# A change to a kernel

A Trainium2 kernel in raw Bass. Each change is traced through the code before it is run; then its result is given, and at the end why.

## The kernel

This version passes the check below. Parts that the changes do not touch are left out, as marked.

~~~python
from contextlib import ExitStack
import math
import concourse.bass as bass
from concourse import mybir
F32 = mybir.dt.float32
I32 = mybir.dt.int32
BF16 = mybir.dt.bfloat16
ALU = mybir.AluOpType
ACT = mybir.ActivationFunctionType
AX_X = mybir.AxisListType.X
P = 128
BATCH, NIMG, NTXT, DIM = 8, 512, 128, 192
NTOK = NIMG + NTXT
TPB = NTOK // P
TILES = BATCH * TPB
TAIL = DIM - P
# ... lines 17 to 20 left out
HALF = 256
# ... lines 22 to 25 left out
INNER = HEADS * DH
# ... lines 27 to 34 left out
def tokenizer(nc, x, txt, bands, tok_w, h, ident, staging, later_weights):
    PAIRS = BANDS // 2
    NS = COORDS // TAIL
    STEPS = 2 * PAIRS
    RING = 2
    with ExitStack() as ctx:
        def sb(name, shape, dt):
            return ctx.enter_context(nc.sbuf_tensor(name, shape, dt))
        def sem(name):
            return ctx.enter_context(nc.semaphore(name))
# ... lines 45 to 52 left out
        xt = sb("xt", [P, 2, NS, HALF], F32)
        near = sb("near", [P, NS, HALF], I32)
        feat = sb("feat", [P, RING, 2 * NS, HALF], F32)
        low = sb("f_low", [P, RING, 2 * NS, HALF], BF16)
        acc = ctx.enter_context(nc.psum_tensor("acc", [P, 2, 2, 512], F32))
        def high(r):
            return feat[:, r].bitcast(BF16)[:, :, 1::2]
        x_in = [sem(f"x_in{i}") for i in range(2)]
# ... lines 61 to 69 left out
        FIRST = ((0, 0), (1, 0), (0, 1), (0, 2), (1, 1), (1, 2))
        LATER = tuple((u, i) for u in range(2) for i in range(PAIRS))
        def at(b, p):
# ... lines 73 to 84 left out
        with nc.Block() as block:
            @block.sync
            def _(sp):
# ... lines 88 to 128 left out
            def _(pe):
# ... lines 130 to 165 left out
            def _(act):
# ... lines 167 to 216 left out
            def _(dve):
                def reduce(b, p):
# ... lines 219 to 227 left out
                    nc.vector.scalar_tensor_tensor(
# ... lines 229 to 231 left out
                        op0=ALU.mult, op1=ALU.subtract).then_inc(reduced, 1)
# ... lines 233 to 236 left out
                def lows(b, p):
# ... lines 238 to 242 left out
                    nc.vector.tensor_tensor(low[:, r], feat[:, r], high(r), ALU.subtract).then_inc(low_ready, 1)
# ... lines 244 to 247 left out
                def batch(b):
                    for p in range(STEPS):
                        if new_pair(b, p):
                            i = at(b, p)[1]
                            for part in range(2):
                                slots = slice(part * NS, (part + 1) * NS)
                                dve.wait_ge(w_hi_ready, 2 * i + part + 1)
                                nc.vector.tensor_tensor(w_b[:, i, slots, DIM:2 * DIM], w_f[i][:, slots],
                                                        w_b[:, i, slots, 0:DIM], ALU.subtract).then_inc(w_lo_ready, 1)
# ... lines 257 to 273 left out
            def _(pool):
                nc.gpsimd.memset(ident[:, :], 0.0).then_inc(zeroed, 1)
# ... lines 276 to 282 stand in the diff
        def sem(name):
            return ctx.enter_context(nc.semaphore(name))
# ... lines 285 to 289 left out
        ps_f = ctx.enter_context(nc.psum_tensor("ps_f", [P, 4, 512], F32))
        wt_in, bias_in, wo_in, small_in = (sem(n) for n in ("wt_in", "bias_in", "wo_in", "small_in"))
        halved, folded, fold_hi, fold_lo = sem("halved"), sem("folded"), sem("fold_hi"), sem("fold_lo")
        kv_hi_done, kv_lo_done, wo_hi_done, wo_lo_done = (sem(n) for n in (
            "kv_hi_done", "kv_lo_done", "wo_hi_done", "wo_lo_done"))
        bias_hi, bias_split, bias_lo, signs_done = sem("bias_hi"), sem("bias_split"), sem("bias_lo"), sem("signs_done")
        bn_done, mean_done, var_done, rstd_done = sem("bn_done"), sem("mean_done"), sem("var_done"), sem("rstd_done")
# ... lines 297 to 308 stand in the diff
                    for sign in range(2):
                        act.dma_start(w[n][:, sign, :], a[n]).then_inc(small_in, 16)
# ... lines 311 to 314 left out
                for u in range(PAIRS):
                    act.wait_ge(folded, u + 1)
                    nc.scalar.activation(w['q_hi'][:, :, u * P:(u + 1) * P],
                                         ps_f[:, u % 4, 0:2 * P].rearrange("p (n c) -> p n c", n=2),
                                         ACT.Copy).then_inc(fold_hi, 1)
                    if u == 2:
                        nc.scalar.activation(w['kv_hi'], kv_f, ACT.Copy).then_inc(kv_hi_done, 1)
                    if u == 8:
                        act.wait_ge(bias_in, 16)
                        nc.scalar.activation(w['q_lo'][TAIL:P, 1, :], bias[TAIL:P, :], ACT.Copy).then_inc(bias_hi, 1)
                    if u == 14:
                        act.wait_ge(bias_split, 1)
                        nc.scalar.activation(
# ... lines 328 to 333 stand in the diff
                act.wait_ge(small_in, 16 * 8)
            @block.gpsimd
            def _(pool):
                def rstd(k):
                    n = slice(k * PART, (k + 1) * PART)
                    pool.wait_ge(mean_done, (k + 1) * PART)
                    nc.gpsimd.tensor_tensor(stats[:, n, 1], stats[:, n, 1], eps, ALU.add).then_inc(var_done, 1)
                    pool.wait_ge(var_done, k + 1)
                    nc.gpsimd.tensor_tensor(stats[:, n, 1], stats[:, n, 1], w['half'][:, 0:PART],
                                            ALU.pow).then_inc(rstd_done, 1)
                PART = 8
                eps = w['eps'][:, 0:PART]
                nc.gpsimd.memset(w['half'][:, :], -0.5).then_inc(halved, 1)
                nc.gpsimd.memset(w['eps'][:, :], LN_EPS).then_inc(eps_set, 1)
                pool.wait_ge(halved, 1)
                pool.wait_ge(eps_set, 1)
                pool.wait_ge(kv_hi_done, 1)
                nc.gpsimd.tensor_tensor(w['kv_lo'], kv_f, w['kv_hi'], ALU.subtract).then_inc(kv_lo_done, 1)
# ... lines 352 to 354 left out
                nc.gpsimd.tensor_tensor(w['wo_lo'][:, :, :], wo_f[:, :, :], w['wo_hi'][:, :, :],
                                        ALU.subtract).then_inc(wo_lo_done, 1)
                for k in range(2, TILES // PART):
                    rstd(k)
                pool.wait_ge(rstd_done, TILES // PART)
            @block.tensor
            def _(pe):
# ... lines 362 to 370 left out
            def _(dve):
                def row_stats(n):
# ... lines 373 to 376 left out
                    for k in range(n, n + 2):
                        dve.wait_ge(bn_done, k + 1)
                        nc.vector.bn_aggr(stats[:, k, :], bn[:, k % 4, :]).then_inc(mean_done, 1)
                for n in range(0, 8, 2):
                    row_stats(n)
                for u in range(PAIRS):
                    dve.wait_ge(fold_hi, u + 1)
                    cols = slice(u * P, (u + 1) * P)
                    src = ps_f[:, u % 4, 0:2 * P].rearrange("p (n c) -> p n c", n=2)
                    nc.vector.tensor_tensor(w['q_lo'][:, 0, cols], src[:, 0], w['q_hi'][:, 0, cols], ALU.subtract)
                    nc.vector.tensor_tensor(w['q_lo'][0:TAIL, 1, cols], src[0:TAIL, 1], w['q_hi'][0:TAIL, 1, cols],
# ... lines 388 to 393 stand in the diff
                                   for v in (bias[:, :], w['q_lo'][:, 1, :]))
                        nc.vector.tensor_tensor(bias_rest[LOW:LOW + 1], next(of_head), next(of_head),
                                                ALU.subtract).then_inc(bias_split, 1)
                dve.wait_ge(small_in, 16 * 8)
# ... lines 398 to 404 stand in the diff
    PER_BATCH = WF_CHUNKS // BATCH
    KBUF = (0, 1, 2, 0, 1, 2, 0, 1, 2, 3)
    with ExitStack() as ctx:
        def sb(name, shape, dt):
# ... lines 409 to 418 stand in the diff
        v_hi = sb("v_hi", [P, 4, HH, KVW], BF16)
# ... lines 420 to 437 stand in the diff
            return (b if isinstance(b, int) else b[1]) % 2
        def last_of(b):
            return b - 1 if isinstance(b, int) else (b[0], b[1] - 1)
# ... lines 441 to 446 left out
        with nc.Block() as block:
            @block.sync
            def _(sp):
                def load(c):
                    k = c % PER_BATCH % 2
                    if c >= 2:
# ... lines 453 to 496 stand in the diff
                    for s in (kpos_lo_ready, kneg_lo_ready, v_hi_ready, v_lo_ready):
                        pe.wait_ge(s, 2 * (TPB * b + t) + hf + 1)
# ... lines 499 to 516 left out
                all_batches(pe, batch)
                for hf in range(2):
                    accumulate(BATCH - 1, TPB - 1, hf, False)
# ... lines 520 to 534 stand in the diff
                    if not (early and 2 * t + hf < 3):
                        act.wait_ge(summed, 2 * n + hf - 2)
                    src = ps_p[:, hf, 0, 0:HC].rearrange("p (h d) -> p h d", h=HH)
                    nc.scalar.activation(kf[:, m, :, 0, :], src, ACT.Relu)
                    nc.scalar.activation(kf[:, m, :, 1, :], src, ACT.Relu, scale=-1.0).then_inc(kf_ready, 1)
                    nc.scalar.activation(v_hi[:, m, :, 0:DH], ps_p[:, hf, 1, 0:HC].rearrange("p (h d) -> p h d", h=HH),
                                         ACT.Copy).then_inc(v_hi_ready, 1)
                def store_kv(of, hf):
                    b = number(of)
                    act.wait_ge(summed, 2 * TPB * b + 2 * (TPB - 1) + hf + 1)
                    nc.scalar.activation(kv_hi[:, b, hf * HH:(hf + 1) * HH, :],
                                         ps_kv[:, side(of), hf, 0:HH * KVW].rearrange("p (h d) -> p h d", h=HH),
                                         ACT.Copy).then_inc(kv_hi_ready, 1)
                def batch(of, first, last):
                    b = number(of)
                    for t in range(TPB):
                        n = TPB * b + t
                        key_features(n, t, 0, first)
# ... lines 553 to 583 stand in the diff
                    if not (early and 2 * t + hf < 3):
                        dve.wait_ge(summed, 2 * n + hf - 2)
                    nc.vector.tensor_tensor(kf_lo[:, m, :, 1, :], kf[:, m, :, 1, :], kf_hi[:, m, :, 1, :],
                                            ALU.subtract).then_inc(kneg_lo_ready, 1)
                    dve.wait_ge(v_hi_ready, 2 * n + hf + 1)
                    nc.vector.tensor_tensor(v_lo[:, m, :, 0:DH], ps_p[:, hf, 1, 0:HC].rearrange("p (h d) -> p h d", h=HH),
                                            v_hi[:, m, :, 0:DH], ALU.subtract).then_inc(v_lo_ready, 1)
                def store_kv(of, hf):
                    b = number(of)
                    dve.wait_ge(kv_hi_ready, 2 * b + hf + 1)
                    nc.vector.tensor_tensor(kv_lo[:, b, hf * HH:(hf + 1) * HH, :],
                                            ps_kv[:, side(of), hf, 0:HH * KVW].rearrange("p (h d) -> p h d", h=HH),
                                            kv_hi[:, b, hf * HH:(hf + 1) * HH, :],
                                            ALU.subtract).then_inc(kv_lo_ready, 1)
                def batch(of, first, last):
                    b = number(of)
                    for t in range(TPB):
                        n = TPB * b + t
                        halves(n, t, 0, first)
# ... lines 603 to 627 stand in the diff
            @block.gpsimd
            def _(pool):
                def batch(b, first):
                    for t in range(TPB):
                        n = TPB * b + t
                        for hf in range(2):
# ... lines 634 to 637 left out
                            nc.gpsimd.tensor_tensor(kf_lo[:, m, :, 0, :], kf[:, m, :, 0, :], kf_hi[:, m, :, 0, :],
                                                    ALU.subtract).then_inc(kpos_lo_ready, 1)
                            if t < PER_BATCH:
                                c = PER_BATCH * b + t
                                cols = slice(hf * HC, (hf + 1) * HC)
                                pool.wait_ge(wf_hi_ready, c + 1)
                                last = nc.gpsimd.tensor_tensor(w['wf_lo'][:, c, cols], wf_f[:, t % 2, cols],
                                                               w['wf_hi'][:, c, cols], ALU.subtract)
                                if hf == 1:
                                    last.then_inc(wf_lo_ready, 1)
                batch(0, True)
                with pool.Fori(1, BATCH) as b:
# ... lines 650 to 658 stand in the diff
    for name, shape in (('sl', (4, NP_)), ('sl_sq', (4, NP_)), ('wd', (2, EXPERTS, HID)), ('wu', (2, DIM)),
                        ('mask', (2, P)), ('own', (P,))):
        size = math.prod(shape)
        flat = big[:, at:at + size]
# ... lines 663 to 666 left out
        ex[name] = flat
        at += size
    return ex
def row_factors(nc, dve, ex, n, sem, base):
    root, fac = ex['root'], ex['fac']
    nc.vector.scalar_tensor_tensor(out=fac[:, n], in0=root[:, 0, n], scalar=DIM ** 0.5, in1=root[:, 1, n],
                                   op0=ALU.mult, op1=ALU.mult).then_inc(sem, 1)
    dve.wait_ge(sem, base + 1)
    nc.vector.tensor_scalar(fac[:, n], fac[:, n], L2_EPS, None, ALU.add).then_inc(sem, 1)
    dve.wait_ge(sem, base + 2)
    nc.vector.reciprocal(fac[:, n], fac[:, n]).then_inc(sem, 1)
    dve.wait_ge(sem, base + 3)
    nc.vector.tensor_tensor(fac[:, n], fac[:, n], root[:, 0, n], ALU.mult).then_inc(sem, 1)
    dve.wait_ge(sem, base + 4)
    nc.vector.scalar_tensor_tensor(out=ex['shift'][:, n], in0=ex['st'][:, n, 0], scalar=-1.0, in1=fac[:, n],
                                   op0=ALU.mult, op1=ALU.mult).then_inc(sem, 1)
def attend(nc, a, ex, w, x_kept, shared, kv_hi, kv_lo, h, ident):
# ... lines 684 to 686 left out
    NO = GH // OCT
    OC = OCT * DH
    FC = INNER // P
    HC = INNER // 2
    RING = 3
    with ExitStack() as ctx:
        def sb(name, shape, dt):
            return ctx.enter_context(nc.sbuf_tensor(name, shape, dt))
        def sem(name):
            return ctx.enter_context(nc.semaphore(name))
# ... lines 697 to 702 left out
        x = flat[:, RING * OC + INNER + OC:].bitcast(BF16).rearrange("p (k n) -> p k n", k=4)
# ... lines 704 to 716 left out
        yst = sb("y_stats", [P, 2], F32)
        ps_a = ctx.enter_context(nc.psum_tensor("ps_a", [P, 3, 512], F32))
# ... lines 719 to 725 stand in the diff
                 "y_turned ys_done ys_lo_done out_proj h_part h_done "
                 "ex_zero ex_const ex_in ex_bn ex_aggr ex_kept ex_var ex_root ex_steps").split()
        s = {n: sem("at_" + n) for n in names}
        turned = [sem(f"at_o_turned{n}") for n in range(2)]
# ... lines 730 to 732 left out
        class Tile:
            def __init__(self, t):
                self.t = t
                self.real = not isinstance(t, int) or 0 <= t < TILES
# ... lines 737 to 746 left out
        def count(tile, k, n):
            return n * tile.t + k + 1
# ... lines 749 to 782 left out
        def free_bank(eng, tile, use):
            k = USES.index(use)
            while True:
# ... lines 786 to 788 left out
                if isinstance(tile.t, int) and tile.t < -1:
                    return
                of, readers = read_after(tile, USES[k])
                if of.real:
                    for name, unit_, n in readers:
                        eng.wait_ge(s[name], count(of, unit_, n))
                    return
        KEPT = TPB * (BATCH - 1)
# ... lines 797 to 804 stand in the diff
                                        (slice(TAIL, P), 2, a['slots'][0:TAIL, 1]),
                                        (slice(TAIL, P), 3, a['slots'][0:TAIL, 0])):
                    sp.dma_start(sl[rows, k, :], source).then_inc(s["ex_in"], 16)
                sp.dma_start(wd[:, 0], a['w_down'][:, 0]).then_inc(s["ex_in"], 16)
                sp.dma_start(wd[0:TAIL, 1], a['w_down'][0:TAIL, 1]).then_inc(s["ex_in"], 16)
                sp.dma_start(wd[TAIL:TAIL + 1, 1], a['b_down'].rearrange("h n -> n h").unsqueeze(0),
# ... lines 811 to 816 left out
                for lo, hi, k in ((0, P, 0), (P, DIM, 1)):
                    sp.dma_start(wu[TAIL:TAIL + EXPERTS, 1, lo:hi],
# ... lines 819 to 822 left out
                def turn_outputs(tile, j):
                    sp.wait_ge(s["o_lo_done"], count(tile, j, NO))
                    if (n := earlier(tile, j, NO, 2)) is not None:
# ... lines 826 to 834 stand in the diff
                            load_x(t + 1)
                        turn_outputs(Tile(t), j)
            @block.tensor
# ... lines 838 to 844 stand in the diff
                    nc.tensor.matmul(out, x[:, 0], w['q_hi'][:, 0, cols], start=True, stop=False)
                    nc.tensor.matmul(out, x[:, 0], w['q_lo'][:, 0, cols], start=False, stop=False)
                    nc.tensor.matmul(out, x[:, 2], w['q_hi'][:, 0, cols], start=False, stop=False)
                    nc.tensor.matmul(out, x[:, 1], w['q_hi'][:, 1, cols], start=False, stop=False)
                    nc.tensor.matmul(out, x[:, 3], w['q_lo'][:, 1, cols], start=False,
                                     stop=True).then_inc(s["queries"], 1)
                def turn_octet(tile, j):
                    pe.wait_ge(s["q_scaled"], count(tile, j, NO))
                    if (n := earlier(tile, 2 * j, 2 * NO, 1)) is not None:
                        pe.wait_ge(s["phi_done"], n)
                    for i in range(PAIRS):
                        last = nc.tensor.transpose(
                            ps_t[:, i * P:(i + 1) * P],
                            z[:, j % 2, 2 * i:2 * i + 2].rearrange("p h d -> p (h d)"), ident[:, :])
                    last.then_inc(s["q_turned"], 1)
                def attend_octet(tile, j):
# ... lines 861 to 863 left out
                    for n in range(OCT):
                        if n % PAIRS == 0:
                            pe.wait_ge(s["phi_lo_done"], count(tile, 2 * j + n // PAIRS, 2 * NO))
# ... lines 867 to 876 left out
                def fuse(tile, j):
                    pe.wait_ge(turned[j % 2], 16 * count(tile, j // 2, NO // 2))
# ... lines 879 to 889 left out
                def turn_y(tile, n, use_tile):
                    pe.wait_ge(s["y_norm"], count(tile, 0, 1))
# ... lines 892 to 927 left out
            def _(act):
                def gelu(tile, j):
                    act.wait_ge(s["queries"], count(tile, j, NO))
# ... lines 931 to 983 left out
            def _(dve):
# ... lines 985 to 1051 left out
                    nc.vector.tensor_copy(ex['st'][:, tile.t, :], ex['now'][:, :]).then_inc(s["ex_kept"], 1)
# ... lines 1053 to 1124 left out
            def _(pool):
# ... lines 1126 to 1130 left out
                    nc.gpsimd.tensor_tensor(ssq[:, j % 2], ssq[:, j % 2], w['half'][:, 0:OCT],
                                            ALU.pow).then_inc(s["q_rstd"], 1)
# ... lines 1133 to 1139 left out
                def rstd_y(tile):
                    pool.wait_ge(s["y_aggr"], count(tile, 0, 1))
                    nc.gpsimd.tensor_tensor(yst[:, 1:2], yst[:, 1:2], w['eps'][:, 0:1], ALU.add).then_inc(s["y_var"], 1)
                    pool.wait_ge(s["y_var"], count(tile, 0, 1))
                    nc.gpsimd.tensor_tensor(yst[:, 1:2], yst[:, 1:2], w['half'][:, 0:1], ALU.pow).then_inc(s["y_rstd"], 1)
                def low_ys(tile):
                    pool.wait_ge(s["ys_done"], count(tile, 1, 2))
                    if (n := earlier(tile, 0, 1, 1)) is not None:
                        pool.wait_ge(s["out_proj"], n)
                    nc.gpsimd.tensor_tensor(ys_lo[:, :], ys, ys_hi, ALU.subtract).then_inc(s["ys_lo_done"], 1)
                def row_roots():
                    n = slice(0, KEPT)
                    var, root, half = ex['st'][:, n, 1], ex['root'], ex['half']
                    pool.wait_ge(s["ex_kept"], KEPT + 1)
                    nc.gpsimd.tensor_tensor(root[:, 0, n], var, ex['eps'][:, n], ALU.add).then_inc(s["ex_var"], 1)
                    nc.gpsimd.tensor_tensor(root[:, 1, n], var, half[:, 1, n], ALU.pow).then_inc(s["ex_root"], 1)
                    pool.wait_ge(s["ex_var"], 1)
                    nc.gpsimd.tensor_tensor(root[:, 0, n], root[:, 0, n], half[:, 0, n], ALU.pow).then_inc(s["ex_root"], 1)
                    norms = ex['sl_n'][:, :, :].rearrange("p k q -> p (k q)")
                    pool.wait_ge(s["ex_steps"], 2)
                    nc.gpsimd.tensor_tensor(norms, norms, half[:, 1, 0:4 * SLOTP], ALU.pow).then_inc(s["ex_root"], 1)
# ... lines 1161 to 1178 left out
                def slot(tile, j):
# ... lines 1180 to 1184 left out
                    if j == 4 and tile.prev().real:
                        rstd_y(tile.prev())
                    if j == 0 and tile.prev().prev().real:
# ... lines 1188 to 1193 stand in the diff
                low_ys(Tile(TILES - 1))
def soft_experts(nc, ex, out, h, ident):
    GROUPS = 2
    GB = BATCH // GROUPS
# ... lines 1198 to 1205 left out
    with ExitStack() as ctx:
        def sb(name, shape, dt=F32):
            return ctx.enter_context(nc.sbuf_tensor(name, shape, dt))
        def sem(name):
            return ctx.enter_context(nc.semaphore("ff_" + name))
        st, root, fac, shift, sl = (ex[n] for n in ("st", "root", "fac", "shift", "sl"))
        bn = sb("bn4", [P, 6])
        warm = sb("warm4", [P, 1])
        xn = sb("xn4", [P, TILES, DIM])
        xt = sb("xt4", [P, TILES // 2, 3 * P])
# ... lines 1216 to 1252 left out
        with nc.Block() as block:
            @block.sync
            def _(sp):
# ... lines 1256 to 1263 left out
            def _(pool):
# ... lines 1265 to 1275 left out
                nc.gpsimd.tensor_tensor(root[:, 1, n], st[:, n, 1], ex['half'][:, 1, n], ALU.pow).then_inc(s["roots"], 1)
                pool.wait_ge(s["var"], 1)
                nc.gpsimd.tensor_tensor(root[:, 0, n], root[:, 0, n], ex['half'][:, 0, n],
                                        ALU.pow).then_inc(s["roots"], 1)
            @block.vector
            def _(dve):
# ... lines 1282 to 1289 left out
                def normalize(pair):
                    if 2 * pair + 1 >= LAST:
                        dve.wait_ge(s["fac_steps"], 5)
                    for n in (2 * pair, 2 * pair + 1):
                        last = nc.vector.tensor_scalar(xn[:, n, :], h[:, n, :], fac[:, n:n + 1], shift[:, n:n + 1],
                                                       ALU.mult, ALU.add)
                    last.then_inc(s["xn_odd"], 1)
# ... lines 1297 to 1386 left out
            def _(act):
                def normalize(pair):
                    if 2 * pair + 1 >= LAST:
                        act.wait_ge(s["fac_steps"], 5)
                    for n in (2 * pair, 2 * pair + 1):
                        last = nc.scalar.activation(xn[:, n, :], h[:, n, :], ACT.Identity, bias=shift[:, n:n + 1],
                                                    scale=fac[:, n:n + 1])
                    last.then_inc(s["xn_even"], 1)
# ... lines 1395 to 1472 left out
            def _(pe):
                def turn_x(pair):
                    side = "odd" if pair % 2 else "even"
                    pe.wait_ge(s["xn_" + side], pair // 2 + 1)
                    if pair >= 4:
                        pe.wait_ge(s["xt_" + side], pair // 2 - 1)
                    both = xn[:, 2 * pair:2 * pair + 2, :].rearrange("p t d -> p (t d)")
                    for k in range(3):
                        last = nc.tensor.transpose(turn_bank(pair)[:, k * P:(k + 1) * P], both[:, k * P:(k + 1) * P],
                                                   ident[:, :])
                    last.then_inc(s["turned"], 1)
                def logits_of(g):
# ... lines 1485 to 1488 left out
                    for t in range(TPB):
                        for part in range(2):
                            for c in range(GB):
                                pair, odd = divmod(TPB * (GB * g + c) + t, 2)
# ... lines 1493 to 1554 left out
                def mix(g, r):
# ... lines 1556 to 1567 left out
                    for t in range(nt):
                        at = slice((t0 + t) * P, (t0 + t + 1) * P)
# ... lines 1570 to 1604 left out
def early_fusion_kernel(nc, a, out):
    with ExitStack() as ctx:
        def sb(name, shape, dt):
            return ctx.enter_context(nc.sbuf_tensor(name, shape, dt))
        h = sb("h", [P, TILES, DIM], F32)
        ident = sb("ident", [P, P], F32)
        staging = sb("staging", [P, QCOLS // P * INNER // 2], F32)
        NQ = G * HEADS // 2 * 2 * P
        wq_t = staging[:, 0:NQ].rearrange("p (n c) -> p n c", c=2 * P)
        kv_f = staging[:, NQ:NQ + 4 * INNER].rearrange("p (k c) -> p k c", k=2)
# ... lines 1615 to 1625 stand in the diff
                 'betaf': sa("betaf", [P, INNER // P], F32), 'bf': sa("bf", [P, INNER], F32),
                 'eps': sa("eps", [P, 8], F32), 'bo': sa("bo", [P, DIM], F32), 'half': sa("half", [P, TILES], F32),
                 'q_hi': sa("q_hi", [P, 2, QCOLS], BF16), 'q_lo': sa("q_lo", [P, 2, QCOLS], BF16),
# ... lines 1629 to 1638 stand in the diff
def _layout(i):
    import numpy as _np
    f = {k: _np.asarray(v) for k, v in i.items()}
    q = COORDS - TAIL
# ... lines 1643 to 1652 left out
    wq_t = _np.concatenate([wq, wq[:, :, P:]], axis=2)
# ... lines 1654 to 1688 left out
~~~

## The check

Each version is built for the chip and then run in the instruction-level simulator with its race detector on. The run must end, and the outputs must be finite and agree with the reference within bounds. A version can fail by a data race, a semaphore race, a deadlock, NaN or inf, wrong values, a read of memory that it has not written, or a refusal by the build. The simulator fills memory that was never written with NaN and refuses most reads of bytes that still belong to an earlier tile. The race detector takes semaphore waits and drains, with what follows from them, as order. Queue order serves between TensorE's matmuls and transposes, except in the row-tile case below; on another engine it does not order a compute instruction's write after an earlier compute instruction's read, whatever the distance. It also counts as data races, when nothing orders them, two engines on one PSUM bank and 32-partition quadrant, reads included; two matmuls from different row tiles of one tiling mode into one bank and quadrant; and two Pool instructions in which different Q7 cores both read or both write the same 16 partitions, the cores being counted from each operand's start partition. A wait on an engine's compute instruction covers its earlier compute instructions. Most reads of SBUF or PSUM bytes last written under another tensor's name are refused, padding included.

## Change 1, to the kernel above

~~~diff
--- before.py
+++ after.py
@@ -276,7 +276,33 @@
                 pool.wait_ge(zeroed, 1)
                 nc.gpsimd.affine_select(out=ident[:, :], in_=ident[:, :], compare_op=ALU.not_equal, fill=1.0,
                                         base=0, pattern=[[-1, P]], channel_multiplier=1).then_inc(ident_ready, 1)
-def attention_weights(nc, a, w, wq_t, kv_f, stats, h, ident):
+class KeyInputs:
+    LEAD = 3
+    RING = (0, 1, 2, 0, 1, 2, 0, 1, 2, 3)
+    PERIOD = len(RING)
+    def __init__(self, nc, sb, sem, xn):
+        self.nc = nc
+        self.xn = xn
+        self.xs = sb("x_halves", [P, 2, 3 * P], BF16)
+        self.xt = sb("x_turned", [P, 4, 3, P], BF16)
+        self.norm, self.high, self.low, self.kept = (sem("x_" + n) for n in ("norm", "high", "low", "kept"))
+        self.turned = [sem(f"x_turned{n}") for n in range(4)]
+    def place(self, half, k):
+        half, k = half + k // self.PERIOD, k % self.PERIOD
+        return self.RING[k], self.RING.count(self.RING[k]) * half + self.RING[:k].count(self.RING[k])
+    def normalize(self, h, stats, n):
+        self.nc.vector.tensor_scalar(self.xn[:, :], h[:, n, :], stats[:, n, 0:1], stats[:, n, 1:2],
+                                     ALU.subtract, ALU.mult).then_inc(self.norm, 1)
+    def high_half(self, x):
+        self.nc.scalar.activation(self.xs[:, x, 0:DIM], self.xn[:, :], ACT.Copy).then_inc(self.high, 1)
+    def low_half(self, x):
+        self.nc.vector.tensor_tensor(self.xs[:, x, 2 * P:3 * P], self.xn[:, 0:P], self.xs[:, x, 0:P], ALU.subtract)
+        self.nc.vector.tensor_tensor(self.xs[:, x, DIM:2 * P], self.xn[:, P:DIM], self.xs[:, x, P:DIM],
+                                     ALU.subtract).then_inc(self.low, 1)
+    def turn(self, sp, n):
+        at, _ = self.place(n // self.PERIOD, n % self.PERIOD)
+        sp.dma_start(self.xt[:, at], self.xs[:, n % 2, :], transpose=True).then_inc(self.turned[at], 16)
+def attention_weights(nc, a, w, wq_t, kv_f, x, stats, h, ident):
     with ExitStack() as ctx:
         def sb(name, shape, dt):
             return ctx.enter_context(nc.sbuf_tensor(name, shape, dt))
@@ -297,12 +323,18 @@
         eps_set = sem("eps_set")
         LOW = 96
         PAIRS = G * HEADS // 2
+        FIRST = 17
         with nc.Block() as block:
             @block.sync
             def _(sp):
                 sp.dma_start(wt[:, :, :], a['wt_diag']).then_inc(wt_in, 16)
                 sp.dma_start(bias[TAIL:P, :], a['bias_rows']).then_inc(bias_in, 16)
                 sp.dma_start(wo_f[:, :, :], a['wo']).then_inc(wo_in, 16)
+                for n in range(x.LEAD):
+                    sp.wait_ge(x.low, n + 1)
+                    x.turn(sp, n)
+                for n in range(x.LEAD):
+                    sp.wait_ge(x.turned[n], 16)
             @block.scalar
             def _(act):
                 for n in ('gt', 'betat'):
@@ -328,6 +360,12 @@
                             w['q_lo'][LOW:LOW + 1, 1, :].rearrange("p (g h d) -> p g h d", g=G, h=HEADS),
                             bias_rest[LOW:LOW + 1].unsqueeze(2).broadcast_to([1, G, HEADS, DH]),
                             ACT.Copy).then_inc(bias_lo, 1)
+                    if FIRST <= u < FIRST + x.LEAD:
+                        n = u - FIRST
+                        act.wait_ge(x.norm, n + 1)
+                        if n >= 2:
+                            act.wait_ge(x.turned[n - 2], 16)
+                        x.high_half(n % 2)
                     if u == 4:
                         act.wait_ge(wo_in, 16)
                         nc.scalar.activation(w['wo_hi'][:, :, :], wo_f[:, :, :], ACT.Copy).then_inc(wo_hi_done, 1)
@@ -388,6 +426,16 @@
                                             ALU.subtract).then_inc(fold_lo, 1)
                     if 8 + 2 * u < TILES:
                         row_stats(8 + 2 * u)
+                    if FIRST < u <= FIRST + x.LEAD:
+                        n = u - FIRST - 1
+                        dve.wait_ge(x.high, n + 1)
+                        x.low_half(n % 2)
+                    if FIRST <= u < FIRST + x.LEAD:
+                        n = u - FIRST
+                        dve.wait_ge(rstd_done, 1)
+                        if n:
+                            dve.wait_ge(x.low, n)
+                        x.normalize(h, stats, n)
                     if u == 12:
                         dve.wait_ge(bias_hi, 1)
                         of_head = (v[LOW:LOW + 1].rearrange("p (g h d) -> p g h d", g=G, h=HEADS)[:, :, 0, :]
@@ -398,7 +446,7 @@
                 for n, sign in (('gt', 0), ('betat', 1)):
                     nc.vector.tensor_scalar(w[n][:, sign, :], w[n][:, sign, :], -1.0, None,
                                             ALU.mult).then_inc(signs_done, 1)
-def keys_and_values(nc, a, w, x_kept, wf_f, kv_hi, kv_lo, stats, h, ident):
+def keys_and_values(nc, a, w, x, x_kept, wf_f, kv_hi, kv_lo, stats, h, ident):
     HH = HEADS // 2
     HC = HH * DH
     WF_CHUNKS = QCOLS // P
@@ -409,10 +457,7 @@
             return ctx.enter_context(nc.sbuf_tensor(name, shape, dt))
         def sem(name):
             return ctx.enter_context(nc.semaphore(name))
-        xn = sb("xn", [P, DIM], F32)
         none_yet = sb("none_yet", [P, 2], F32)
-        xs = sb("x_halves", [P, 2, 4 * P], BF16)
-        xt = sb("x_turned", [P, 2, 3, P], BF16)
         kf = sb("kf", [P, 4, HH, 2, DH], F32)
         kf_hi = kf[:, :, :, :, :].bitcast(BF16)[:, :, :, :, 1::2]
         kf_lo = sb("kf_lo", [P, 4, HH, 2, DH], BF16)
@@ -420,18 +465,18 @@
         v_lo = sb("v_lo", [P, 4, HH, KVW], BF16)
         ps_p = ctx.enter_context(nc.psum_tensor("ps_p", [P, 2, 2, 512], F32))
         ps_kv = ctx.enter_context(nc.psum_tensor("ps_kv", [P, 2, 2, 512], F32))
-        ones_set, x_norm, xh_ready, xl_ready = (sem(n) for n in ("ones_set", "x_norm", "xh_ready", "xl_ready"))
-        turned, kept = ([sem(f"x_{name}{n}") for n in range(2)] for name in ("turned", "kept"))
+        ones_set = sem("ones_set")
         projected, kf_ready, kpos_lo_ready, kneg_lo_ready, v_hi_ready, v_lo_ready = (sem(n) for n in (
             "projected", "kf_ready", "kpos_lo_ready", "kneg_lo_ready", "v_hi_ready", "v_lo_ready"))
         summed, kv_hi_ready, kv_lo_ready = sem("summed"), sem("kv_hi_ready"), sem("kv_lo_ready")
         wf_in = [sem(f"wf_in{i}") for i in range(2)]
         wf_hi_ready, wf_lo_ready = sem("wf_hi_ready"), sem("wf_lo_ready")
         wf = a['wf']
-        def halved(b, t):
+        def parity(b, t):
+            return (TPB * (b if isinstance(b, int) else b[1]) + t) % 2
+        def place(b, t):
             half, odd = (b // 2, b % 2) if isinstance(b, int) else b
-            k = TPB * odd + t
-            return k % 2, TPB * half + k // 2
+            return x.place(half, TPB * odd + t)
         def number(b):
             return b if isinstance(b, int) else 2 * b[0] + b[1]
         def side(b):
@@ -453,44 +498,49 @@
                         sp.wait_ge(wf_lo_ready, c // PER_BATCH * PER_BATCH + (0, -1, 1)[c % PER_BATCH])
                     sp.dma_start(wf_f[:, k, :], wf[c]).then_inc(wf_in[k], 16)
                 def turn_x(n):
-                    sp.wait_ge(xl_ready, n + 1)
-                    if n >= 2:
-                        sp.wait_ge(projected, 2 * n - 2)
-                    sp.dma_start(xt[:, n % 2], xs[:, n % 2, 0:3 * P], transpose=True).then_inc(turned[n % 2], 16)
-                    sp.dma_start(x_kept[n], xs[:, n % 2, :]).then_inc(kept[n % 2], 16)
+                    sp.wait_ge(x.low, n + 1)
+                    last = max((m for m in range(n) if x.RING[m % x.PERIOD] == x.RING[n % x.PERIOD]), default=None)
+                    if last is not None:
+                        sp.wait_ge(projected, 2 * last + 2)
+                        sp.wait_ge(x.kept, 16 * (last + 1))
+                    x.turn(sp, n)
+                def keep_x(n):
+                    at, uses = x.place(n // x.PERIOD, n % x.PERIOD)
+                    sp.wait_ge(x.turned[at], 16 * uses + 16)
+                    if n:
+                        sp.wait_ge(x.kept, 16 * n)
+                    sp.dma_start(x_kept[n], x.xt[:, at].rearrange("p k n -> p (k n)")).then_inc(x.kept, 16)
                 load(0)
                 load(1)
-                for n in range(2):
-                    turn_x(n)
                 for n in range(TILES):
                     b, t = divmod(n, TPB)
-                    if n + 2 < TILES:
-                        turn_x(n + 2)
+                    if n + x.LEAD < TILES:
+                        turn_x(n + x.LEAD)
                     if t == 1:
                         load(PER_BATCH * b + 2)
                     if t == 4 and b + 1 < BATCH:
                         for k in range(2):
                             load(PER_BATCH * (b + 1) + k)
-                for k in range(2):
-                    sp.wait_ge(kept[k], 16 * TILES // 2)
+                    keep_x(n)
+                sp.wait_ge(x.kept, 16 * TILES)
             @block.tensor
             def _(pe):
                 def project(b, t, hf, early):
                     n = TPB * number(b) + t
-                    x, uses = halved(b, t)
+                    at, uses = place(b, t)
                     if hf == 0:
-                        pe.wait_ge(turned[x], 16 * uses + 16)
+                        pe.wait_ge(x.turned[at], 16 * uses + 16)
                     if not early:
                         pe.wait_ge(kf_ready, 2 * n + hf - 1)
                         pe.wait_ge(v_lo_ready, 2 * n + hf - 1)
                     for kv in range(2):
                         cols = slice(kv * INNER + hf * HC, kv * INNER + (hf + 1) * HC)
                         out = ps_p[:, hf, kv, 0:HC]
-                        nc.tensor.matmul(out, xt[:, x, 0], w['kv_hi'][:, 0, cols], start=True, stop=False)
-                        nc.tensor.matmul(out, xt[:, x, 0], w['kv_lo'][:, 0, cols], start=False, stop=False)
-                        nc.tensor.matmul(out, xt[:, x, 2], w['kv_hi'][:, 0, cols], start=False, stop=False)
-                        nc.tensor.matmul(out, xt[:, x, 1], w['kv_hi'][:, 1, cols], start=False, stop=False)
-                        last = nc.tensor.matmul(out, xt[:, x, 1], w['kv_lo'][:, 1, cols], start=False, stop=True)
+                        nc.tensor.matmul(out, x.xt[:, at, 0], w['kv_hi'][:, 0, cols], start=True, stop=False)
+                        nc.tensor.matmul(out, x.xt[:, at, 0], w['kv_lo'][:, 0, cols], start=False, stop=False)
+                        nc.tensor.matmul(out, x.xt[:, at, 2], w['kv_hi'][:, 0, cols], start=False, stop=False)
+                        nc.tensor.matmul(out, x.xt[:, at, 1], w['kv_hi'][:, 1, cols], start=False, stop=False)
+                        last = nc.tensor.matmul(out, x.xt[:, at, 1], w['kv_lo'][:, 1, cols], start=False, stop=True)
                     last.then_inc(projected, 1)
                 def accumulate(of, t, hf, first_batch):
                     b = number(of)
@@ -520,15 +570,10 @@
             @block.scalar
             def _(act):
                 def high_x(b, t):
-                    n = TPB * number(b) + t
-                    x, uses = halved(b, t)
-                    act.wait_ge(x_norm, n + 1)
-                    if not (isinstance(b, int) and n < 2):
-                        act.wait_ge(turned[x], 16 * uses)
-                        act.wait_ge(kept[x], 16 * uses)
-                    nc.scalar.activation(xs[:, x, 0:P], xn[:, 0:P], ACT.Copy)
-                    nc.scalar.activation(xs[:, x, P:].rearrange("p (k c) -> p k c", k=3)[:, 0:3:2, 0:TAIL],
-                                         xn[:, P:DIM].unsqueeze(1).broadcast_to([P, 2, TAIL]), ACT.Copy).then_inc(xh_ready, 1)
+                    act.wait_ge(x.norm, TPB * number(b) + t + 1)
+                    at, uses = place(b, t - 2)
+                    act.wait_ge(x.turned[at], 16 * uses + 16)
+                    x.high_half(parity(b, t))
                 def key_features(n, t, hf, early):
                     m = KBUF[2 * t + hf]
                     act.wait_ge(projected, 2 * n + hf + 1)
@@ -553,31 +598,24 @@
                         if t < 2 and not first:
                             store_kv(last_of(of), t)
                         key_features(n, t, 1, first)
-                        if not (last and t >= TPB - 3):
-                            high_x(of, t + 3)
+                        if not (last and t >= TPB - x.LEAD):
+                            high_x(of, t + x.LEAD)
                         if t < PER_BATCH:
                             act.wait_ge(wf_in[t % 2], 16 * b + 16 if t == 1 else 32 * b + 8 * t + 16)
                             nc.scalar.activation(w['wf_hi'][:, PER_BATCH * b + t, :], wf_f[:, t % 2, :],
                                                  ACT.Copy).then_inc(wf_hi_ready, 1)
-                act.wait_ge(ones_set, 12)
-                for t in range(3):
-                    high_x(0, t)
+                act.wait_ge(ones_set, 8)
                 all_batches(act, batch)
                 store_kv(BATCH - 1, 0)
                 store_kv(BATCH - 1, 1)
             @block.vector
             def _(dve):
                 def normalize(n):
-                    if not (isinstance(n, int) and n == 0):
-                        dve.wait_ge(xl_ready, n)
-                    nc.vector.tensor_scalar(xn[:, :], h[:, n, :], stats[:, n, 0:1], stats[:, n, 1:2],
-                                            ALU.subtract, ALU.mult).then_inc(x_norm, 1)
+                    dve.wait_ge(x.low, n)
+                    x.normalize(h, stats, n)
                 def low_x(b, t):
-                    x, _ = halved(b, t)
-                    dve.wait_ge(xh_ready, TPB * number(b) + t + 1)
-                    nc.vector.tensor_tensor(xs[:, x, 2 * P:3 * P], xn[:, 0:P], xs[:, x, 0:P], ALU.subtract)
-                    nc.vector.tensor_tensor(xs[:, x, P + TAIL:2 * P], xn[:, P:DIM], xs[:, x, P:P + TAIL],
-                                            ALU.subtract).then_inc(xl_ready, 1)
+                    dve.wait_ge(x.high, TPB * number(b) + t + 1)
+                    x.low_half(parity(b, t))
                 def halves(n, t, hf, early):
                     m = KBUF[2 * t + hf]
                     dve.wait_ge(kf_ready, 2 * n + hf + 1)
@@ -603,25 +641,16 @@
                         if t < 2 and not first:
                             store_kv(last_of(of), t)
                         halves(n, t, 1, first)
-                        if not (last and t >= TPB - 3):
-                            low_x(of, t + 3)
-                        if not (last and t >= TPB - 4):
-                            normalize(n + 4)
+                        if not (last and t >= TPB - x.LEAD):
+                            low_x(of, t + x.LEAD)
+                        if not (last and t >= TPB - x.LEAD - 1):
+                            normalize(n + x.LEAD + 1)
                 for t_, v in ((v_hi, 1.0), (v_lo, 0.0)):
                     for m in range(4):
                         nc.vector.memset(t_[:, m, :, DH:KVW], v).then_inc(ones_set, 1)
-                for x in range(2):
-                    nc.vector.memset(xs[:, x, 3 * P + TAIL:], 0.0).then_inc(ones_set, 1)
-                dve.wait_ge(ones_set, 10)
-                for x in range(2):
-                    nc.vector.memset(xs[:, x, 3 * P + TAIL:].rearrange("p (k c) -> p k c", k=2)[:, :, 0:1],
-                                     1.0).then_inc(ones_set, 1)
                 for hf in range(2):
                     nc.vector.memset(none_yet[:, hf:hf + 1], 0.0).then_inc(kv_lo_ready, 1)
-                for n in range(3):
-                    normalize(n)
-                    low_x(0, n)
-                normalize(3)
+                normalize(x.LEAD)
                 all_batches(dve, batch)
                 store_kv(BATCH - 1, 0)
                 store_kv(BATCH - 1, 1)
@@ -650,9 +679,11 @@
                     batch(b, False)
 def expert_tiles(sb):
     big = sb("ex_big", [P, 2 * INNER], F32)
+    small = sb("ex_small", [P, 6 * TILES], F32)
     ex = {'bn': sb("ex_bn", [P, 6], F32), 'now': sb("ex_now", [P, 2], F32), 'st': sb("ex_st", [P, TILES, 2], F32),
-          'root': sb("ex_root", [P, 2, TILES], F32), 'fac': sb("ex_fac", [P, TILES], F32),
-          'shift': sb("ex_shift", [P, TILES], F32), 'half': sb("ex_half", [P, 2, TILES], F32),
+          'root': small[:, 0:2 * TILES].rearrange("p (k n) -> p k n", k=2), 'fac': small[:, 2 * TILES:3 * TILES],
+          'shift': small[:, 3 * TILES:4 * TILES], 'half': small[:, 4 * TILES:].rearrange("p (k n) -> p k n", k=2),
+          'xn': small[:, 0:DIM],
           'eps': sb("ex_eps", [P, TILES], F32), 'scale': sb("ex_scale", [P, 1], F32),
           'sl_n': sb("ex_slots_norm", [P, 4, SLOTP], F32), 'staged': big[:, :].rearrange("p (k c) -> p k c", k=2)}
     at = 0
@@ -719,7 +750,7 @@
         ps_t = ctx.enter_context(nc.psum_tensor("ps_t3", [P, 512], F32))
         ps_o = ctx.enter_context(nc.psum_tensor("ps_o", [P, 2, 512], F32))
         ps_y = ctx.enter_context(nc.psum_tensor("ps_y", [P, 2, 512], F32))
-        names = ("x_in "
+        names = ("x_in x_ones "
                  "queries gelu_done q_sum centered squared q_ssq_s q_var q_rstd q_scaled "
                  "q_turned phi_done phi_lo_done attended den_done rec_done o_done "
                  "o_hi_done o_lo_done fused y_moved y_bn_s y_aggr y_var y_rstd y_norm "
@@ -797,8 +828,15 @@
         with nc.Block() as block:
             @block.sync
             def _(sp):
+                def load_x(t):
+                    if t:
+                        sp.wait_ge(s["queries"], NO * t)
+                    kept = x_kept[t].rearrange("p (k n) -> p k n", k=3)
+                    sp.dma_start(x[:, 0:3], kept).then_inc(s["x_in"], 16)
+                    sp.dma_start(x[0:TAIL, 3], kept[0:TAIL, 1]).then_inc(s["x_in"], 16)
                 sl, wd, wu = ex['sl'], ex['wd'], ex['wu']
-                sp.dma_start(x[:, :, :], x_kept[0], transpose=True).then_inc(s["x_in"], 16)
+                sp.wait_ge(s["x_ones"], 1)
+                load_x(0)
                 sp.wait_ge(s["ex_zero"], 1)
                 for rows, k, source in ((slice(0, P), 0, a['slots'][:, 0]), (slice(0, TAIL), 1, a['slots'][0:TAIL, 1]),
                                         (slice(0, TAIL), 2, a['slots'][TAIL:P, 0]),
@@ -826,9 +864,6 @@
                         sp.wait_ge(s["fused"], n)
                     sp.dma_start(ot[:, j % 2].rearrange("p k i n -> p (k i) n"),
                                  oh[:, j % 2].rearrange("p k c -> p (k c)"), transpose=True).then_inc(turned[j % 2], 16)
-                def load_x(t):
-                    sp.wait_ge(s["queries"], NO * t)
-                    sp.dma_start(x[:, :, :], x_kept[t], transpose=True).then_inc(s["x_in"], 16)
                 for t in range(TILES):
                     for j in range(NO):
                         if j == 0 and t + 1 < TILES:
@@ -838,7 +873,8 @@
             def _(pe):
                 def queries(tile, j, use_tile):
                     if j == 0:
-                        pe.wait_ge(s["x_in"], 16 * count(tile, 0, 1))
+                        pe.wait_ge(s["x_in"], 32 * count(tile, 0, 1))
+                        pe.wait_ge(s["x_ones"], 3)
                     free_bank(pe, use_tile, f"oct{j}")
                     out = ps_a[:, bank[f"oct{j}"], 0:OC]
                     cols = slice(j * OC, (j + 1) * OC)
@@ -1188,6 +1224,11 @@
                         low_ys(tile.prev().prev())
                     if tile.real:
                         low_phi(tile, j)
+                nc.gpsimd.memset(x[:, 3], 0.0).then_inc(s["x_ones"], 1)
+                pool.wait_ge(s["x_ones"], 1)
+                for row in (TAIL, 96):
+                    nc.gpsimd.memset(x[row:row + 1, 3], 1.0).then_inc(s["x_ones"], 1)
+                    pool.wait_ge(s["x_ones"], 2 + (row - TAIL) // 32)
                 nc.gpsimd.memset(ex['sl'][:, :, :], 0.0).then_inc(s["ex_zero"], 1)
                 expert_constants()
                 all_slots(pool, slot)
@@ -1615,11 +1656,11 @@
         tokenizer(nc, a['x'], a['txt'], a['bands'], a['tok_w'], h, ident, staging,
                   [(wq_t, a['wq_t']), (kv_f, a['kv_w'])])
         ex = expert_tiles(sb)
-        x_kept = nc.dram_tensor("x_kept", (TILES, P, 4 * P), BF16, kind="Internal").ap()
+        x_kept = nc.dram_tensor("x_kept", (TILES, P, 3 * P), BF16, kind="Internal").ap()
         with ExitStack() as attn:
             def sa(name, shape, dt):
                 return attn.enter_context(nc.sbuf_tensor(name, shape, dt))
-            stats = sa("stats", [P, TILES, 2], F32)
+            stats = ex['st']
             kv_hi = sa("kvs_hi", [P, BATCH, HEADS, KVW], BF16)
             kv_lo = sa("kvs_lo", [P, BATCH, HEADS, KVW], BF16)
             w = {'gt': sa("gt", [P, 2, G], F32), 'betat': sa("betat", [P, 2, G], F32), 'gf': sa("gf", [P, INNER // P], F32),
@@ -1629,10 +1670,13 @@
                  'wo_hi': sa("wo_hi", [P, INNER // P, DIM], BF16), 'wo_lo': sa("wo_lo", [P, INNER // P, DIM], BF16)}
             shared = sa("shared", [P, 2, 2 * INNER], F32)
             w['kv_hi'], w['kv_lo'] = (shared[:, n].bitcast(BF16).rearrange("p (k c) -> p k c", k=2) for n in range(2))
-            attention_weights(nc, a, w, wq_t, kv_f, stats, h, ident)
             w['wf_hi'] = staging[:, :].bitcast(BF16).rearrange("p (c n) -> p c n", n=INNER)
             w['wf_lo'] = sa("wf_lo", [P, QCOLS // P, INNER], BF16)
-            keys_and_values(nc, a, w, x_kept, ex['staged'], kv_hi, kv_lo, stats, h, ident)
+            with ExitStack() as keys:
+                x = KeyInputs(nc, lambda *v: keys.enter_context(nc.sbuf_tensor(*v)),
+                              lambda name: keys.enter_context(nc.semaphore(name)), ex['xn'])
+                attention_weights(nc, a, w, wq_t, kv_f, x, stats, h, ident)
+                keys_and_values(nc, a, w, x, x_kept, ex['staged'], kv_hi, kv_lo, stats, h, ident)
             attend(nc, a, ex, w, x_kept, shared, kv_hi, kv_lo, h, ident)
         soft_experts(nc, ex, out, h, ident)
 _OUTS = [((8, 640, 192), 'float32')]
~~~

### Trace

1. The diff in order.
 - New class `KeyInputs`: tiles `x_halves` [P,2,384] and `x_turned` [P,4,3,128]; semaphores `norm`, `high`, `low`, `kept`, `turned[0..3]`; ring 0,1,2,0,1,2,0,1,2,3.
 - `attention_weights`: tiles 0 to 2 are normalized, split and turned at `u` = 17 to 20.
 - `keys_and_values`: old tiles and semaphores go, with the ones columns; SP gets a new `turn_x` and a new `keep_x`; PE, ACT and DVE use the new counts.
 - `expert_tiles`: `root`, `fac`, `shift`, `half` become views of `ex_small`, and `xn` overlays columns 0:192.
 - `attend`: two plain loads per tile on `x_in`; Pool writes `x[:, 3]` under `x_ones`.
 - Top level: `x_kept` is [40,P,384], `stats` is `ex['st']`, and `wf_lo` is allocated before `attention_weights`.

2. Layout of a half. `high_half` writes columns 0:192, `low_half` writes 256:384 and 192:256. All 384 columns are written before `turn` reads them. After the transpose, block 0 is the high part, block 1 holds the high tail on partitions 0:64 and the low tail on 64:128, and block 2 is the low part. `project` uses the blocks in the same roles as before.

3. Early stage: does any wait cross? At `u`=17 DVE waits `rstd_done` 1 and then normalizes tile 0; ACT waits `norm` 1 after its own `fold_hi` 18, which DVE needed first. At `u`=18 DVE waits `high` 1, does the low half, waits `low` 1 and normalizes tile 1. At `u`=19 ACT waits `norm` 3 and `turned[0]` 16; SP turns tile 0 at `low` 1. At `u`=20 DVE closes tile 2. The calls for `rstd(0)` and `rstd(1)` are in left-out lines. Nothing printed forms a cycle here, and the rewrite of `xs[0]` comes after `turned[0]`.

4. Entering the keys block, `low` is 3, `turned[0..2]` are 16 each, and `kept` is 0. The only line that increments `kept` is in `keep_x`: `sp.dma_start(x_kept[n], ...).then_inc(x.kept, 16)`, and its only call is in SP's tile loop.

5. SP's loop by hand. At n=0, `if n + x.LEAD < TILES: turn_x(n + x.LEAD)` calls `turn_x(3)`. Inside it, `last = max((m for m in range(n) if x.RING[m % x.PERIOD] == x.RING[n % x.PERIOD]), default=None)` scans m = 0, 1, 2 for RING value 0, since RING[3] = 0. Only m=0 matches, so `last` = 0 and is not None.

6. The waits of `turn_x(3)`: `x.low` at 4, `projected` at 2, then `x.kept` at 16*(0+1) = 16. Can the first two be met? DVE issues `normalize(x.LEAD)` for tile 3; ACT's `high_x(0, 3)` waits `turned[1]` at 16, already there; DVE's `low_x` brings `low` to 4. PE projects both halves of tile 0 from slot 0, giving `projected` 2. Both are reachable on the printed lines.

7. Is the third wait reachable? `keep_x(0)` stands at the end of the same trip, after `turn_x(3)` and the two `load` conditions:
 - `if n + x.LEAD < TILES:` then `turn_x(n + x.LEAD)`
 - `if t == 1:`, `if t == 4 ...:`
 - `keep_x(n)`
 SP runs its waits in program order, so the store that would raise `kept` to 16 is behind the wait that asks for it. No trip before n=0 stores anything, and the SP block of `attention_weights` only turns tiles and waits on `turned`. `kept` stays 0.

8. Could a later trip have been fine? At n=6, `turn_x(9)` uses slot 3 for the first time, with `last` None, so no wait is made. At n=7, `turn_x(10)` needs slot 0, last used by tile 6, so `kept` 112, and `keep_x(6)` has been issued by then. Only distance-3 reuses need the store of the same trip: tiles 3 to 8 of each period. Tile 3 is reached first, so the later trips never run.

9. The consequences. SP stands at `wait_ge(x.kept, 16)`. PE finishes tiles 0 to 2 and stops on `turned[0]` at 32 for tile 3 (slot 0, `uses` = 1, 16*1+16). ACT and DVE stop in turn for lack of `projected`. Engines are joined only through semaphores, as the Trainium skill's architecture page says, and none of these waits has another source.

10. Remaining places, briefly. `attend`: Pool takes `x_ones` 1, 2, 3; SP's load after 1 writes partitions 0:64 of block 3, disjoint from rows 64 and 96, and PE waits for 3. `x_in` rises by 32 per tile and PE waits 32 times the count; the next load follows `queries` at `NO * t`. `xn` and `half` share bytes but are used in different blocks, under one tensor name.

11. Space: the keys block changes by 4608 new bytes against 4352 old plus 320 of `stats`, so it shrinks by 64. In `attention_weights` `wf_lo` and the new tiles now coexist with `wt`, whose shape is left out, so that total cannot be formed; the usable room on trn2 is about 208 KiB by the Trainium skill's SBUF page. This leaves a small doubt about a refusal by the build.

12. Forecast: on every schedule SP waits in `turn_x(3)` for a store it issues only afterwards. That is a certain hang, ranked above the unproved space question; no race or wrong value found comes before it.

Verdict before the run: it deadlocks (chance of passing: 3 in 100).

### Result

The version deadlocked.

~~~text
DeadlockException: Deadlock detected!
simulate(): machine quiescent with 11 timeline(s) still parked — deadlock:
  Core 0: SP waits for an instruction of its own.
  The program has branches, so an instruction said to be still to come may never run.
  Core 0: SP is stuck at I-2616 (DmaTransposeAnt, kernel.py:304): x_kept (Sem128) is 0 and must be >= 16. SP I-2618 (DMACopy, kernel.py:512) would add 16, but comes 1 instruction after this wait, on the same engine; 39 more instructions would add to it.
  Core 0: PL is stuck at I-5734 (TensorTensor, kernel.py:673): wf_hi_ready (Sem166) is 2 and must be >= 3. ACT I-4510 (Activation, kernel.py:605) would add 1, but comes 1 instruction after I-4508, where ACT is stuck; 9 more instructions would add to it.
  Core 0: DVE is stuck at I-5088 (TensorTensor, kernel.py:299): x_high (Sem126) is 5 and must be >= 6. ACT I-4508 (Activation, kernel.py:297) would add 1, but ACT is stuck at it; 14 more instructions would add to it.
  Core 0: PE is stuck at I-3086 (EventSemaphore, just before ke
~~~

## Trying a fix

Step 7 found it: `x_kept` at 0 against 16 is the wait in `turn_x(3)`, and the "DMACopy" one instruction later on SP is `keep_x(0)`. The store must be issued before the reuse that waits for it, so `keep_x(n)` belongs ahead of `turn_x(n + x.LEAD)`.

~~~diff
--- before.py
+++ after.py
@@ -515,4 +515,5 @@
                 for n in range(TILES):
                     b, t = divmod(n, TPB)
+                    keep_x(n)
                     if n + x.LEAD < TILES:
                         turn_x(n + x.LEAD)
@@ -522,5 +523,4 @@
                         for k in range(2):
                             load(PER_BATCH * (b + 1) + k)
-                    keep_x(n)
                 sp.wait_ge(x.kept, 16 * TILES)
             @block.tensor
~~~

`keep_x(n)` waits only for the transpose of tile n, issued at least three tiles back, and for earlier stores. The newest tile that `turn_x(n + 3)` can need stored is n, so its wait is now met. SP has also seen `turned[at]` before raising it again. Counts and space stay unchanged. The remaining risk is a race or wrong value in later keys tiles or in `attend`, which the deadlock hid; the printed counts there agree. Chance of passing: 85 in 100.

The patched version passed the check.

The run confirms that storing tile n before `turn_x(n + x.LEAD)` ends the deadlock, and that nothing it hid fails the check; the patched version was not run on a chip. The patch cures the fault: the `x.kept` wait stays. At distance-3 reuses SP waits for the store it has just issued before it issues the refill, so the two cannot overlap. Moving the `turn_x` call below `keep_x(n)` would order them too, but behind the loads (not run).

## Why change 1 failed

An engine that waits for a count that only its own later instructions can bring never gets there; the rule follows from the code and the message. Before the change `turn_x` waited on SP for `xl_ready` and `projected` and for no store; the store, which read `xs`, followed the transpose directly, and the wait that kept `xs` from being rewritten before that store was done stood on ACT. A chip would hang too (not run), since the Trainium skill's debugging page lists an unsatisfiable semaphore wait as a cause of hangs.

The trace in hindsight. The forecast was right. Steps 5 to 7 decided it.

Step 9 is wrong in "ACT and DVE stop in turn for lack of `projected`". The message has DVE waiting for `x_high` at 6 with 5 reached, and ACT stuck at the activation that would add it. `projected` reaches 6 from tiles 0 to 2; ACT likely waits for `turned[0]` at 32, needed before the high half of tile 5. The same step's "PE finishes tiles 0 to 2" holds only for their projections: the second half of tile 2 is accumulated only after `kpos_lo_ready` reaches 6, and Pool is stuck at the first half of tile 2, with at most 5 given.

Step 7 is wrong in "only turns tiles and waits on `turned`": that SP block also issues three loads and waits on `x.low`. None of these touches `kept`. Step 8's "so no wait is made" holds only for the waits on `projected` and `x.kept`: `turn_x(9)` still waits for `x.low`.

Step 3 leaned on the left-out `rstd` calls, and step 11 left the space total open. The failing version's run got past both, and the patched version passed with them unchanged.

To carry over. When a ring's refill gains a wait on a store that the same engine issues, run one reuse of each distance by hand, the shortest first, and check that the store of the slot's previous user stands earlier in that engine's program order.
